# A change to a kernel

A Trainium2 kernel in Tile for eight cores. Each change is traced through the code before it is run; then its result is given, and at the end why.

## The inputs

From the reference program:

~~~python
kernel_name = 'mk_adj_ffn_d1_adj_r2_e00a68'
~~~

The reference program's inputs, by name, type and shape, before any split over the cores:

~~~text
x: bfloat16 [10000, 128]
adj: bfloat16 [10000, 10000]
L0_gnn_item_feat: bfloat16 [10000, 128]
L0_gnn_W_item: bfloat16 [128, 128]
L0_gnn_b_item: bfloat16 [128]
L0_gnn_W_user: bfloat16 [128, 128]
L0_gnn_b_user: bfloat16 [128]
L0_ffn_gate_w: bfloat16 [128, 8]
L0_ffn_gate_b: bfloat16 [8]
L0_ffn_w1: bfloat16 [8, 128, 512]
L0_ffn_b1: bfloat16 [8, 512]
L0_ffn_w2: bfloat16 [8, 512, 128]
L0_ffn_b2: bfloat16 [8, 128]
~~~

## The kernel

This version passes the check below. Lines that stand in the diff are not repeated here, as marked.

~~~python
import concourse.bass as bass
from concourse import mybir
DT = mybir.dt
ACTF = mybir.ActivationFunctionType
OP = mybir.AluOpType
AX = mybir.AxisListType
ET = mybir.EngineType
BF, F32, U32, I32 = DT.bfloat16, DT.float32, DT.uint32, DT.int32
N, D, F, E = 10000, 128, 512, 8
CAP = 1563
Q = 2496
NB = 39
REM = N - 4 * Q
NCH = 10
# ... lines 15 to 21 stand in the diff
    return (1024 * k, 128) if k < 9 else (9216, 98)
def kernel(tc, ins, outs):
    nc = tc.nc
    adj = ins["adj"]
    feat = ins["L0_gnn_item_feat"]
    x = ins["x"]
    out = outs[0]
    pid = nc.sync.snap(nc.sync.partition_id())
    base128 = nc.sync.snap(pid * 128)
    base98 = nc.sync.snap(pid * 98)
    def row_slice(k, lo=0, n=None):
        b, r = rows_of(k)
        return bass.ds((base128 if k < 9 else base98) + (b + lo), r if n is None else n)
    with (
        tc.sbuf_pool(name="const", bufs=1) as cp,
        tc.sbuf_pool(name="nat", bufs=7) as natp,
        tc.sbuf_pool(name="tt", bufs=4) as ttp,
        tc.sbuf_pool(name="work", bufs=2) as wp,
        tc.psum_pool(name="acc", bufs=2) as accp,
        tc.psum_pool(name="f1", bufs=3) as f1p,
        tc.psum_pool(name="y", bufs=1) as yp,
# ... lines 43 to 61 stand in the diff
            k, p = divmod(i, NP)
            t = natp.tile([128, 4, PB * 64], BF, name="nat")
            nats[i] = t
            if k == 9:
                nc.gpsimd.memset(t[:, 3].bitcast(U32), 0)
            for a in range(4):
                cols = slice(a * Q + p * PB * 64, a * Q + (p + 1) * PB * 64)
                P = slice(32 * a, 32 * a + 32)
                if k < 9:
                    nc.sync.dma_start(
                        out=t[P], in_=adj[row_slice(k), cols].rearrange("(g s) c -> s g c", s=32)
                    )
                else:
                    nc.sync.dma_start(
# ... lines 76 to 113 stand in the diff
            es = slice(4 * h, 4 * h + 4)
            nc.sync.dma_start(out=w1[:, es], in_=ins["L0_ffn_w1"][es].rearrange("e d f -> d e f"))
            nc.sync.dma_start(
                out=w2[:, es].rearrange("p e c d -> p e (c d)"),
                in_=ins["L0_ffn_w2"][es].rearrange("e (p c) d -> p e (c d)", c=4),
            )
        onesf = cp.tile([128, 128], F32, name="onesf")
        nc.gpsimd.memset(onesf[:], 1.0)
        idf = cp.tile([128, 128], F32, name="idf")
# ... lines 123 to 143 stand in the diff
        xsT = cp.tile([128, 1024], BF, name="xsT")
        nc.gpsimd.memset(xsT[:], 0.0)
# ... lines 146 to 158 stand in the diff
            if flip[0]:
# ... lines 160 to 204 stand in the diff
            st = wp.tile([128, 6], F32, name="st")
            nc.vector.bn_stats(st[:], src)
            mv = wp.tile([128, 2], F32, name="mv", bufs=4)
            nc.vector.bn_aggr(mv[:], st[:])
            rs = wp.tile([128, 1], F32, name="rs", bufs=4)
# ... lines 210 to 321 stand in the diff
            slot = wp.tile([128, 4], F32, name="slot")
# ... lines 323 to 329 stand in the diff
            nc.vector.tensor_scalar(slot[:, 0:nt], slot[:, 0:nt], -1.0, None, op0=OP.add)
# ... lines 331 to 365 stand in the diff
                if c == 0:
                    hids[e] = wp.tile([128, 4, 512], BF, name="hid")
                p1 = f1p.tile([128, 512], F32, name="f1")
                nc.tensor.matmul(
                    p1[:].shape_from_register(wreg[e]), lhsT=w1[:, e, c::4],
                    rhs=xsE[:, e].shape_from_register(wreg[e]), start=True, stop=True,
                )
                nc.scalar.activation(
                    hids[e][:, c].shape_from_register(areg[e]), p1[:].shape_from_register(areg[e]),
                    ACTF.Relu, bias=b1[:, e, c : c + 1],
                )
            def ff2(e, c):
                if c == 0:
                    pys[e] = yp.tile([128, 512], F32, name="y")
                nc.tensor.matmul(
                    pys[e][:].shape_from_register(wreg[e]), lhsT=w2[:, e, c],
                    rhs=hids[e][:, c].shape_from_register(wreg[e]), start=(c == 0), stop=(c == 3),
                )
                if c == 3:
                    nc.scalar.activation(
                        xsE[:, e].shape_from_register(areg[e]),
                        pys[e][:].shape_from_register(areg[e]), ACTF.Identity, bias=b2T[:, e : e + 1],
                    )
                    ceng.tensor_copy(ysT[:, bass.ds(base[e], 512)], xsE[:, e])
            for e in range(E + 1):
                for c in range(4):
                    if e < E:
# ... lines 393 to 523 stand in the diff
~~~

## The check

Each version is built for the chip and then run in the instruction-level simulator with its race detector on. The run must end, and the outputs must be finite and agree with the reference within bounds. A version can fail by a data race, a semaphore race, a deadlock, NaN or inf, wrong values, a read of memory that it has not written, or a refusal by the build. The simulator fills memory that was never written with NaN and refuses most reads of bytes that still belong to an earlier tile. Tile gives a tile its slot at its first write; tiles of one tag take their slots in the order in which the code first writes them, while other ready work may be reordered; a deadlock over slots is found when the kernel is built.

## Change 1, to the kernel above

~~~diff
--- before.py
+++ after.py
@@ -15,7 +15,10 @@
 NP = 3
 PB = NB // NP
 FMAX = 3.4028234663852886e38
-BATCHES = ((0, 1, 2, 3), (4, 5, 6, 7), (8, 9))
+BATCHES = ((0, 1, 2, 3), (4, 5, 6, 7))
+DENSE = (8, 9)
+NA = 8
+W = 2 * D + 2
 def input_shard_spec():
     return {}
 def rows_of(k):
@@ -43,19 +46,15 @@
         tc.psum_pool(name="tp", bufs=2) as tpp,
         tc.manual_schedule(engines={ET.PE, ET.DVE, ET.Activation, ET.SP}),
     ):
-        wi = cp.tile([128, 128], BF, name="wi")
-        wu = cp.tile([128, 128], BF, name="wu")
-        bi = cp.tile([1, 4, 128], BF, name="bi")
-        frem = cp.tile([REM, 128], BF, name="frem")
-        nc.scalar.dma_start(out=wi[:], in_=ins["L0_gnn_W_item"][:, :])
-        fn = cp.tile([128, NB, 2, D], BF, name="fn", tag="big")
+        fn = cp.tile([128, NB, W], BF, name="fn")
+        nc.gpsimd.memset(fn[:, :, 0:1], 1.0)
+        nc.gpsimd.memset(fn[:, :, W - 1 : W], 1.0)
         def load_f(i):
             b0, b1 = i * PB, (i + 1) * PB
             for a in range(4):
                 src = feat[a * Q : (a + 1) * Q, :].rearrange("(b q e) k -> q b (e k)", q=32, e=2)
                 (nc.scalar if a % 2 else nc.sync).dma_start(
-                    out=fn[32 * a : 32 * a + 32, b0:b1].rearrange("q b e k -> q b (e k)"),
-                    in_=src[:, b0:b1],
+                    out=fn[32 * a : 32 * a + 32, b0:b1, 1 : W - 1], in_=src[:, b0:b1]
                 )
         nats = {}
         def load_nat(i):
@@ -76,38 +75,47 @@
                         out=t[P, 0:3], in_=adj[row_slice(k, 0, 96), cols].rearrange("(g s) c -> s g c", s=32)
                     )
                     nc.sync.dma_start(out=t[32 * a : 32 * a + 2, 3], in_=adj[row_slice(k, 96, 2), cols])
-        load_f(0)
-        load_f(1)
-        load_f(2)
-        load_nat(0)
         xin = cp.tile([128, NCH, D], BF, name="xin")
         rem = cp.tile([128, NCH, REM], BF, name="rem")
         nc.gpsimd.memset(xin[:, 9], 0.0)
         nc.gpsimd.memset(rem[:, 9], 0.0)
+        wi = cp.tile([128, 128], BF, name="wi")
+        wu = cp.tile([128, 128], BF, name="wu")
+        frem = cp.tile([REM, W // 2 + 1], BF, name="frem")
+        nc.gpsimd.memset(frem[:], 0.0)
+        nc.gpsimd.memset(frem[:, 0:1], 1.0)
+        nc.gpsimd.dma_start(out=frem[:, 1 : D + 1], in_=feat[4 * Q : N, :])
+        nc.gpsimd.dma_start(out=wu[:], in_=ins["L0_gnn_W_user"][:, :])
+        nc.gpsimd.dma_start(out=wi[:], in_=ins["L0_gnn_W_item"][:, :])
+        load_nat(0)
+        load_f(0)
+        nc.sync.dma_start(
+            out=rem[:, 0:9],
+            in_=adj[0:9216, 4 * Q : N].rearrange("(k c p) d -> (c p) k d", c=8, p=128)[bass.ds(base128, 128)],
+        )
         nc.sync.dma_start(
             out=xin[:, 0:9],
             in_=x[0:9216, :].rearrange("(k c p) d -> (c p) k d", c=8, p=128)[bass.ds(base128, 128)],
         )
+        load_nat(1)
+        load_f(1)
+        load_nat(2)
+        load_f(2)
         nc.sync.dma_start(out=xin[:98, 9], in_=x[row_slice(9), :])
-        nc.sync.dma_start(
-            out=rem[:, 0:9],
-            in_=adj[0:9216, 4 * Q : N].rearrange("(k c p) d -> (c p) k d", c=8, p=128)[bass.ds(base128, 128)],
-        )
         nc.sync.dma_start(out=rem[:98, 9], in_=adj[row_slice(9), 4 * Q : N])
-        nc.gpsimd.dma_start(out=wu[:], in_=ins["L0_gnn_W_user"][:, :])
-        for i in range(4):
-            nc.gpsimd.dma_start(out=bi[:, i], in_=ins["L0_gnn_b_item"][:].unsqueeze(0))
-        nc.gpsimd.dma_start(out=frem[:], in_=feat[4 * Q : N, :])
-        bu_h = cp.tile([128, 1], BF, name="bu_h")
-        nc.gpsimd.dma_start(out=bu_h[:], in_=ins["L0_gnn_b_user"][:].unsqueeze(1))
+        bias3_h = cp.tile([3, D], BF, name="bias3_h")
+        nc.gpsimd.dma_start(out=bias3_h[0:2], in_=ins["L0_gnn_b_item"][:].partition_broadcast(2))
+        nc.gpsimd.dma_start(out=bias3_h[2:3], in_=ins["L0_gnn_b_user"][:].unsqueeze(0))
         gw_h = cp.tile([128, E], BF, name="gw_h")
         nc.gpsimd.dma_start(out=gw_h[:], in_=ins["L0_ffn_gate_w"][:, :])
-        gb_h = cp.tile([128, E], BF, name="gb_h")
-        nc.gpsimd.dma_start(out=gb_h[:], in_=ins["L0_ffn_gate_b"][:].partition_broadcast(128))
+        gb_h = cp.tile([1, E], BF, name="gb_h")
+        nc.gpsimd.dma_start(out=gb_h[:], in_=ins["L0_ffn_gate_b"][:].unsqueeze(0))
         b1_h = cp.tile([128, E, 4], BF, name="b1_h")
         nc.gpsimd.dma_start(out=b1_h[:], in_=ins["L0_ffn_b1"].rearrange("e (p c) -> p e c", c=4))
         b2_h = cp.tile([E, D], BF, name="b2_h")
         nc.gpsimd.dma_start(out=b2_h[:], in_=ins["L0_ffn_b2"][:, :])
+        b2r = cp.tile([1, E, D], BF, name="b2r")
+        nc.gpsimd.dma_start(out=b2r[:].rearrange("p e d -> p (e d)"), in_=ins["L0_ffn_b2"].rearrange("e d -> (e d)").unsqueeze(0))
         w1 = cp.tile([128, E, F], BF, name="w1")
         w2 = cp.tile([128, E, 4, D], BF, name="w2")
         def load_w(h):
@@ -123,21 +131,21 @@
         nc.gpsimd.affine_select(idf[:], onesf[:], pattern=[[1, 128]], compare_op=OP.is_equal, fill=0.0, base=0, channel_multiplier=-1)
         idb = cp.tile([128, 128], BF, name="idb")
         nc.gpsimd.tensor_copy(idb[:], idf[:])
+        mhalf = cp.tile([128, 1], F32, name="mhalf")
+        nc.gpsimd.memset(mhalf[:], -0.5)
         tri = cp.tile([128, 128], BF, name="tri")
         nc.gpsimd.affine_select(tri[:], onesf[:], pattern=[[1, 128]], compare_op=OP.is_ge, fill=0.0, base=0, channel_multiplier=-1)
         oneb = cp.tile([128, 128], BF, name="oneb")
         nc.gpsimd.memset(oneb[:], 1.0)
-        mhalf = cp.tile([128, 1], F32, name="mhalf")
-        nc.gpsimd.memset(mhalf[:], -0.5)
         ioti = cp.tile([128, 512], I32, name="ioti")
         nc.gpsimd.iota(ioti[:], pattern=[[1, 512]], base=0, channel_multiplier=0)
         iot = cp.tile([128, 512], F32, name="iot")
         nc.gpsimd.tensor_copy(iot[:], ioti[:])
-        bu = cp.tile([128, 1], F32, name="bu")
-        nc.gpsimd.tensor_copy(bu[:], bu_h[:])
+        bias3 = cp.tile([3, D], F32, name="bias3")
+        nc.gpsimd.tensor_copy(bias3[:], bias3_h[:])
         gw = cp.tile([128, E], F32, name="gw")
         nc.gpsimd.tensor_copy(gw[:], gw_h[:])
-        gb = cp.tile([128, E], F32, name="gb")
+        gb = cp.tile([1, E], F32, name="gb")
         nc.gpsimd.tensor_copy(gb[:], gb_h[:])
         b1 = cp.tile([128, E, 4], F32, name="b1")
         nc.gpsimd.tensor_copy(b1[:], b1_h[:])
@@ -146,13 +154,32 @@
         xsE = cp.tile([128, E, 512], BF, name="xsE")
         ysT = cp.tile([128, 1024], BF, name="ysT")
         nc.gpsimd.memset(ysT[:], 0.0)
+        rsT = cp.tile([3, 2, 128], F32, name="rsT")
+        nc.gpsimd.memset(rsT[:], 1.0)
+        KE = NA * E
+        eqm = cp.tile([KE, E], F32, name="eqm")
+        nc.gpsimd.memset(eqm[:], 0.0)
+        for k in range(NA):
+            nc.gpsimd.affine_select(eqm[:], eqm[:], pattern=[[-1, E]], compare_op=OP.not_equal, fill=1.0, base=-E * k, channel_multiplier=1)
+        ltm = cp.tile([KE, NA + 1], F32, name="ltm")
+        nc.gpsimd.affine_select(ltm[:], onesf[:KE, : NA + 1], pattern=[[E, NA + 1]], compare_op=OP.is_gt, fill=0.0, base=0, channel_multiplier=-1)
+        eqk = cp.tile([KE, NA + 1], F32, name="eqk")
+        nc.gpsimd.affine_select(eqk[:], onesf[:KE, : NA + 1], pattern=[[E, NA + 1]], compare_op=OP.is_gt, fill=0.0, base=E, channel_multiplier=-1)
+        nc.gpsimd.tensor_tensor(eqk[:], eqk[:], ltm[:], op=OP.subtract)
+        mlt = cp.tile([KE, NA + 1, E], F32, name="mlt")
+        meq = cp.tile([KE, NA + 1, E], F32, name="meq")
+        for dst, src in ((mlt, ltm), (meq, eqk)):
+            nc.gpsimd.tensor_tensor(
+                dst[:], src[:].unsqueeze(2).to_broadcast([KE, NA + 1, E]),
+                eqm[:].unsqueeze(1).to_broadcast([KE, NA + 1, E]), op=OP.mult,
+            )
+        mk = cp.tile([KE, 16], F32, name="mk")
+        nc.gpsimd.memset(mk[:, 0:8], 1.0)
+        nc.gpsimd.memset(mk[:, 8:16], 0.0)
+        ppid = nc.gpsimd.snap(nc.gpsimd.partition_id())
+        mpid = cp.tile([KE, 8], F32, name="mpid")
+        nc.gpsimd.tensor_copy(mpid[:], mk[:, bass.ds(8 - ppid, 8)])
         tr = nc.tensor.transpose
-        wT = cp.tile([128, 2, 128], BF, name="wT")
-        pw = tpp.tile([128, 1024], BF, name="tp")
-        tr(pw[:, 0:128], wi[:], idb[:])
-        nc.scalar.copy(wT[:, 0], pw[:, 0:128])
-        h = cp.tile([128, NB * 2, D], BF, name="h")
-        fnf = fn[:].rearrange("p b e k -> p (b e) k")
         flip = [0]
         def evac(dst, src):
             flip[0] ^= 1
@@ -160,45 +187,18 @@
                 nc.vector.tensor_copy(dst, src)
             else:
                 nc.scalar.copy(dst, src)
-        groups = [(g0, min(4, 2 * NB - g0)) for g0 in range(0, 2 * NB, 4)]
-        fts = {}
-        def h_transpose(j):
-            g0, n = groups[j]
-            pt = f1p.tile([128, 4, 128], BF, name="f1")
-            for i in range(n):
-                tr(pt[:, i], fnf[:, g0 + i], idb[:])
-            ft = wp.tile([128, 4, 128], BF, name="ft", bufs=3)
-            evac(ft[:, :n], pt[:, :n])
-            fts[j] = ft
-        def h_multiply(j):
-            g0, n = groups[j]
-            ph = tpp.tile([128, 4, 128], F32, name="tp")
-            nc.tensor.matmul(ph[:, :n], lhsT=oneb[0:1, :], rhs=bi[:, :n], start=True, stop=False)
-            for i in range(n):
-                nc.tensor.matmul(ph[:, i], lhsT=fts[j][:, i], rhs=wT[:, 0], start=False, stop=(i == n - 1))
-            evac(h[:, g0 : g0 + n], ph[:, :n])
-        h_transpose(0)
-        h_transpose(1)
-        for j in range(len(groups)):
-            if j + 2 < len(groups):
-                h_transpose(j + 2)
-            h_multiply(j)
-        hrem = cp.tile([REM, D], BF, name="hrem")
-        pr = f1p.tile([128, 1024], BF, name="f1")
-        tr(pr[:, :REM], frem[:], idb[:REM, :REM])
-        frT = wp.tile([128, REM], BF, name="frT")
-        nc.scalar.copy(frT[:], pr[:, :REM])
-        ph = tpp.tile([128, 128], F32, name="tp")
-        nc.tensor.matmul(ph[:REM, :], lhsT=oneb[0:1, :REM], rhs=bi[:, 0], start=True, stop=False)
-        nc.tensor.matmul(ph[:REM, :], lhsT=frT[:], rhs=wT[:, 0], start=False, stop=True)
-        nc.scalar.copy(hrem[:], ph[:REM, :])
-        pw = tpp.tile([128, 1024], BF, name="tp")
-        tr(pw[:, 0:128], wu[:], idb[:])
-        nc.scalar.copy(wT[:, 1], pw[:, 0:128])
+        wiT = cp.tile([128, 128], F32, name="wiT")
+        wuT = cp.tile([128, 128], BF, name="wuT")
         b2T = cp.tile([128, E], F32, name="b2T")
-        pw = tpp.tile([128, 1024], BF, name="tp")
-        tr(pw[:, 0:E], b2_h[:], idb[:E, :E])
-        nc.scalar.copy(b2T[:], pw[:, 0:E])
+        def weights_gen():
+            pw = tpp.tile([128, 1024], BF, name="tp")
+            tr(pw[:, 0:128], wi[:], idb[:])
+            tr(pw[:, 128:256], wu[:], idb[:])
+            tr(pw[:, 256 : 256 + E], b2_h[:], idb[:E, :E])
+            nc.scalar.copy(wiT[:], pw[:, 0:128])
+            nc.scalar.copy(wuT[:], pw[:, 128:256])
+            nc.scalar.copy(b2T[:], pw[:, 256 : 256 + E])
+            yield 1
         xhT = cp.tile([128, NCH, 128], BF, name="xhT")
         remT = cp.tile([REM, NCH, 128], BF, name="remT")
         def ln_stats(src):
@@ -210,112 +210,199 @@
             nc.gpsimd.tensor_scalar(rs[:], mv[:, 1:2], 1e-5, None, op0=OP.add)
             nc.gpsimd.tensor_tensor(rs[:], rs[:], mhalf[:], op=OP.pow)
             return mv, rs
-        def ln_apply(dst, src, mv, rs):
-            nc.vector.tensor_scalar(dst, src, mv[:, 0:1], rs[:], op0=OP.subtract, op1=OP.mult)
+        def rem_step(k):
+            pt = tpp.tile([128, 1024], BF, name="tp")
+            tr(pt[:REM, 128:256], rem[:, k], idb[:])
+            nc.scalar.copy(remT[:, k], pt[:REM, 128:256])
         def prep_gen(k):
             mv, rs = ln_stats(xin[:, k])
-            yield
+            yield 2
             xh = wp.tile([128, D], BF, name="xh")
-            ln_apply(xh[:], xin[:, k], mv, rs)
-            yield
+            nc.gpsimd.tensor_scalar(xh[:], xin[:, k], mv[:, 0:1], rs[:], op0=OP.subtract, op1=OP.mult)
+            yield 14
             pt = tpp.tile([128, 1024], BF, name="tp")
             tr(pt[:, 0:128], xh[:], idb[:])
-            tr(pt[:REM, 128:256], rem[:, k], idb[:])
             nc.scalar.copy(xhT[:, k], pt[:, 0:128])
-            nc.scalar.copy(remT[:, k], pt[:REM, 128:256])
+            yield 1
         x1 = cp.tile([128, NCH, D], F32, name="x1")
         z = cp.tile([128, NCH, D], F32, name="z")
-        xnb = cp.tile([128, NCH, D], BF, name="xnb")
-        oh = cp.tile([128, NCH, 2 * E], BF, name="oh")
+        xnb = cp.tile([128, NA, D], BF, name="xnb")
+        oh = cp.tile([128, 2, NCH, E], BF, name="oh")
+        ohu = cp.tile([128, len(DENSE), E], U32, name="ohu")
         prb = cp.tile([128, NCH], F32, name="prb")
         rank = cp.tile([128, NCH], F32, name="rank")
-        cnt = cp.tile([1, NCH, E], F32, name="cnt")
-        nc.gpsimd.memset(oh[:, 9], 0.0)
+        nc.gpsimd.memset(oh[:, 0, 9], 0.0)
         accs = {}
-        def transpose_piece(i):
-            tt = ttp.tile([128, 4, PB, 32], U32, name="tt")
+        def transpose_piece(i, half):
+            if half == 0:
+                tts[i] = ttp.tile([128, PB, 4, 32], U32, name="tt")
+            b = slice(0, 7) if half == 0 else slice(7, PB)
             nc.vector.transpose(
-                out=tt[:].rearrange("p g b s -> p g (b s)"), in_=nats[i][:].bitcast(U32)
-            )
-            return tt[:].bitcast(BF).rearrange("p g b (s e) -> p g b s e", e=2)
-        def main_gen(i, ttb):
+                out=tts[i][:, b], in_=nats[i][:].bitcast(U32).rearrange("p g (b w) -> p b g w", w=32)[:, b]
+            )
+        tts = {}
+        def main_gen(i):
             k, p = divmod(i, NP)
+            ttb = tts[i][:].bitcast(BF).rearrange("p b g (s e) -> p b (g s) e", e=2)
             if p == 0:
-                accs[k] = accp.tile([128, 4, 32], F32, name="acc")
-                nc.tensor.matmul(accs[k][:], lhsT=wT[:, 1], rhs=xhT[:, k], start=True, stop=False)
-                nc.tensor.matmul(accs[k][:], lhsT=hrem[:], rhs=remT[:, k], start=False, stop=False)
+                accs[k] = accp.tile([128, W // 2 + 1], F32, name="acc")
+                nc.tensor.matmul(accs[k][:], lhsT=remT[:, k], rhs=frem[:], start=True, stop=False)
             for b in range(PB):
                 for e in range(2):
-                    j = 2 * (p * PB + b) + e
+                    j = p * PB + b
                     nc.tensor.matmul(
-                        accs[k][:], lhsT=h[:, j], rhs=ttb[:, :, b, :, e], start=False, stop=(j == 2 * NB - 1)
+                        accs[k][:, e : e + D + 1], lhsT=ttb[:, b, :, e],
+                        rhs=fn[:, j, e * (D + 1) : (e + 1) * (D + 1)],
+                        start=False, stop=(j == NB - 1 and e == 1),
                     )
                 yield
         def post_gen(k):
             r = rows_of(k)[1]
-            gT = wp.tile([128, 128], F32, name="gT")
-            nc.scalar.activation(gT[:], accs[k][:].rearrange("p g s -> p (g s)"), ACTF.Relu, bias=bu[:])
-            yield
+            ag = wp.tile([128, W // 2 + 1], F32, name="ag")
+            nc.scalar.copy(ag[:], accs[k][:])
+            yield 5
+            pa = tpp.tile([128, 256], F32, name="tp")
+            tr(pa[0:2, 128:256], ag[:, 0 : D + 2 : D + 1], idf[:])
+            tr(pa[:, 0:128], ag[:, 1 : D + 1], idf[:])
+            nc.scalar.copy(rsT[0:2, k % 2], pa[0:2, 128:256])
+            agT = wp.tile([128, 128], F32, name="agT")
+            nc.scalar.copy(agT[:], pa[:, 0:128])
+            yield 6
             px = tpp.tile([128, 128], F32, name="tp")
-            tr(px[:], gT[:], idf[:])
-            nc.vector.tensor_tensor(x1[:, k], px[:], xin[:, k], op=OP.add)
+            nc.tensor.matmul(px[:], lhsT=xhT[:, k], rhs=wuT[:], start=True, stop=False)
+            nc.tensor.matmul(px[:], lhsT=rsT[:, k % 2], rhs=bias3[:], start=False, stop=False)
+            nc.tensor.matmul(px[:], lhsT=agT[:], rhs=wiT[:], start=False, stop=True)
+            yield 2
+            nc.vector.scalar_tensor_tensor(x1[:, k], px[:], 0.0, xin[:, k], op0=OP.max, op1=OP.add)
             mv, rs = ln_stats(x1[:, k])
-            yield
+            yield 5
             xn = wp.tile([128, D], F32, name="xn")
-            ln_apply(xn[:], x1[:, k], mv, rs)
-            nc.gpsimd.tensor_copy(xnb[:, k], xn[:])
-            yield
+            nc.vector.tensor_scalar(xn[:], x1[:, k], mv[:, 0:1], rs[:], op0=OP.subtract, op1=OP.mult)
+            if k < NA:
+                nc.gpsimd.tensor_copy(xnb[:, k], xn[:])
+            yield 11
             pn = tpp.tile([128, 128], F32, name="tp")
             tr(pn[:], xn[:], idf[:])
             xnT = wp.tile([128, 128], F32, name="xnT")
             nc.scalar.copy(xnT[:], pn[:])
-            yield
+            if k in DENSE:
+                xnTb = wp.tile([128, 128], BF, name="xnTb")
+                nc.scalar.copy(xnTb[:], pn[:])
+                start(dense_gen(k, xnTb), ("dense", k), 5)
+            yield 6
             pl = tpp.tile([128, 512], F32, name="tp")
-            nc.tensor.matmul(pl[:, 0:E], lhsT=xnT[:], rhs=gw[:], start=True, stop=True)
+            nc.tensor.matmul(pl[:, 0:E], lhsT=xnT[:], rhs=gw[:], start=True, stop=False)
+            nc.tensor.matmul(pl[:, 0:E], lhsT=onesf[0:1, :], rhs=gb[:], start=False, stop=True)
             lg = wp.tile([128, E], F32, name="lg")
-            nc.vector.tensor_tensor(lg[:], pl[:, 0:E], gb[:], op=OP.add)
+            nc.scalar.copy(lg[:], pl[:, 0:E])
+            yield 3
             mx = wp.tile([128, 8], F32, name="mx")
             nc.vector.max(mx[:], lg[:])
             ix = wp.tile([128, 8], U32, name="ix")
             nc.vector.max_index(ix[:], mx[:], lg[:])
             ixf = wp.tile([128, 1], F32, name="ixf")
             nc.vector.tensor_copy(ixf[:], ix[:, 0:1])
-            nc.vector.tensor_scalar(oh[:r, k, 0:E], iot[:r, 0:E], ixf[:r], None, op0=OP.is_equal)
-            nc.vector.tensor_scalar(oh[:r, k, E : 2 * E], iot[:r, 0:E], ixf[:r], None, op0=OP.is_gt)
+            nc.vector.tensor_scalar(oh[:r, 0, k], iot[:r, 0:E], ixf[:r], None, op0=OP.is_equal)
+            if k in DENSE:
+                nc.vector.tensor_scalar(ohu[:, k - NA], iot[:, 0:E], ixf[:], None, op0=OP.is_equal)
+            else:
+                nc.vector.tensor_scalar(oh[:r, 1, k], iot[:r, 0:E], ixf[:r], None, op0=OP.is_gt)
             ng = wp.tile([128, 1], F32, name="ng")
             nc.gpsimd.tensor_scalar(ng[:], mx[:, 0:1], -1.0, None, op0=OP.mult)
-            yield
             ex = wp.tile([128, E], F32, name="ex")
             se = wp.tile([128, 1], F32, name="se")
+            yield 8
             nc.scalar.activation(ex[:], lg[:], ACTF.Exp, bias=ng[:], accum_out=se[:])
+            yield 4
             pc = tpp.tile([128, 512], F32, name="tp")
-            nc.tensor.matmul(pc[:, 0:E], lhsT=tri[:], rhs=oh[:, k, 0:E], start=True, stop=True)
-            nc.tensor.matmul(pc[0:1, 16 : 16 + E], lhsT=oneb[:, 0:1], rhs=oh[:, k, 0:E], start=True, stop=True)
-            nc.scalar.copy(cnt[:, k], pc[0:1, 16 : 16 + E])
+            nc.tensor.matmul(pc[:, 0:E], lhsT=tri[:], rhs=oh[:, 0, k], start=True, stop=True)
+            yield 2
             junk = wp.tile([128, E], F32, name="junk")
             nc.vector.scalar_tensor_tensor(
-                junk[:], pc[:, 0:E], 1.0, oh[:, k, 0:E], op0=OP.mult, op1=OP.mult, accum_out=rank[:, k : k + 1]
+                junk[:], pc[:, 0:E], 1.0, oh[:, 0, k], op0=OP.mult, op1=OP.mult, accum_out=rank[:, k : k + 1]
             )
             nc.vector.reciprocal(prb[:, k : k + 1], se[:])
+        def nan_to_num(dst, yb):
+            fin = wp.tile([128, D], U32, name="fin")
+            nc.vector.tensor_scalar(fin[:], yb, 0.0, 0.0, op0=OP.mult, op1=OP.is_equal)
+            t1 = wp.tile([128, D], F32, name="t1")
+            nc.gpsimd.tensor_scalar(t1[:], yb, FMAX, 1e4, op0=OP.is_gt, op1=OP.mult)
+            t2 = wp.tile([128, D], F32, name="t2")
+            nc.gpsimd.tensor_scalar(t2[:], yb, -FMAX, -1e4, op0=OP.is_lt, op1=OP.mult)
+            nc.gpsimd.tensor_tensor(dst, t1[:], t2[:], op=OP.add)
+            return fin
+        def dense_gen(k, xnTb):
+            last = k == NCH - 1
+            hids, pys = {}, {}
+            ysel = wp.tile([128, D], F32, name="ysel")
+            nc.gpsimd.memset(ysel[:], 0.0)
+            def ff1(e):
+                hids[e] = wp.tile([128, 4, 128], BF, name="hidd", bufs=3)
+                p1 = f1p.tile([128, 512], F32, name="f1")
+                for c in range(4):
+                    nc.tensor.matmul(p1[:, 128 * c : 128 * c + 128], lhsT=w1[:, e, c::4], rhs=xnTb[:], start=True, stop=True)
+                for c in range(4):
+                    src = p1[:, 128 * c : 128 * c + 128]
+                    if c % 2 if last else c == 3:
+                        nc.vector.tensor_scalar(hids[e][:, c], src, b1[:, e, c : c + 1], 0.0, op0=OP.add, op1=OP.max)
+                    else:
+                        nc.scalar.activation(hids[e][:, c], src, ACTF.Relu, bias=b1[:, e, c : c + 1])
+            def ff2(e):
+                if e % 4 == 0:
+                    pys[e // 4] = (yp if e == 0 else tpp).tile([128, 512], F32, name="y" if e == 0 else "tp")
+                    nc.tensor.matmul(
+                        pys[e // 4][:], lhsT=oneb[0:1, :], rhs=b2r[:, e : e + 4].rearrange("p e d -> p (e d)"),
+                        start=True, stop=False,
+                    )
+                py = pys[e // 4][:, D * (e % 4) : D * (e % 4) + D]
+                for c in range(4):
+                    nc.tensor.matmul(py, lhsT=hids[e][:, c], rhs=w2[:, e, c], start=False, stop=(e % 4 == 3 and c == 3))
+            def select(h):
+                for e in range(4 * h, 4 * h + 4):
+                    nc.vector.copy_predicated(
+                        ysel[:], ohu[:, k - NA, e : e + 1].to_broadcast([128, D]), pys[h][:, D * (e % 4) : D * (e % 4) + D]
+                    )
+            ff1(0)
+            yield 3
+            ff1(1)
+            for e in range(2, E):
+                yield 4
+                ff1(e)
+                yield 3
+                ff2(e - 2)
+                if e == 7:
+                    select(0)
+            yield 3
+            ff2(6)
+            yield 3
+            ff2(7)
+            select(1)
+            yb = wp.tile([128, D], F32, name="yb")
+            nc.vector.tensor_scalar(yb[:], ysel[:], prb[:, k : k + 1], None, op0=OP.mult)
+            fin = nan_to_num(z[:, k], yb[:])
+            yield 3
+            nc.vector.copy_predicated(z[:, k], fin[:], yb[:])
         def batch_gen(bi_):
             ks = BATCHES[bi_]
             nt = len(ks)
-            ceng = nc.vector if bi_ == len(BATCHES) - 1 else nc.gpsimd
+            ceng = nc.gpsimd
             T = 128 * nt
             run = wp.tile([128, 4, E], BF, name="run")
-            tot = wp.tile([128, 2 * E], BF, name="tot")
-            nc.gpsimd.tensor_tensor(tot[:], oh[:, ks[0]], oh[:, ks[1]], op=OP.add)
+            tot = wp.tile([128, 2, E], BF, name="tot")
+            nc.gpsimd.tensor_tensor(tot[:], oh[:, :, ks[0]], oh[:, :, ks[1]], op=OP.add)
             for k in ks[2:]:
-                nc.gpsimd.tensor_tensor(tot[:], tot[:], oh[:, k], op=OP.add)
-            nc.gpsimd.tensor_copy(run[:, 0], tot[:, E : 2 * E])
+                nc.gpsimd.tensor_tensor(tot[:], tot[:], oh[:, :, k], op=OP.add)
+            nc.gpsimd.tensor_copy(run[:, 0], tot[:, 1])
             for i in range(1, nt):
-                nc.gpsimd.tensor_tensor(run[:, i], run[:, i - 1], oh[:, ks[i - 1], 0:E], op=OP.add)
+                nc.gpsimd.tensor_tensor(run[:, i], run[:, i - 1], oh[:, 0, ks[i - 1]], op=OP.add)
+            yield 12
             ps = tpp.tile([128, 512], F32, name="tp")
-            nc.tensor.matmul(ps[:, 0 : 2 * E], lhsT=oneb[:], rhs=tot[:], start=True, stop=True)
+            nc.tensor.matmul(ps[:, 0 : 2 * E], lhsT=oneb[:], rhs=tot[:].rearrange("p h e -> p (h e)"), start=True, stop=True)
             nc.tensor.matmul(
                 ps[:, 64 : 64 + nt * E], lhsT=oneb[:], rhs=run[:, 0:nt].rearrange("p i e -> p (i e)"),
                 start=True, stop=True,
             )
+            yield 2
             reg_i = wp.tile([1, 2 * E], I32, name="reg_i")
             nc.vector.tensor_scalar(reg_i[:, 0:E], ps[0:1, 0:E], 1.0, None, op0=OP.max)
             nc.vector.tensor_copy(reg_i[:, E : 2 * E], ps[0:1, E : 2 * E])
@@ -323,7 +410,7 @@
             for i, k in enumerate(ks):
                 junk = wp.tile([128, E], F32, name="junk")
                 nc.vector.scalar_tensor_tensor(
-                    junk[:], ps[:, 64 + i * E : 64 + (i + 1) * E], 1.0, oh[:, k, 0:E],
+                    junk[:], ps[:, 64 + i * E : 64 + (i + 1) * E], 1.0, oh[:, 0, k],
                     op0=OP.mult, op1=OP.mult, accum_out=slot[:, i : i + 1],
                 )
             nc.vector.tensor_tensor(slot[:, 0:nt], slot[:, 0:nt], rank[:, ks[0] : ks[0] + nt], op=OP.add)
@@ -331,35 +418,37 @@
             perm = wp.tile([128, 4, 512], BF, name="perm", bufs=1)
             for i in range(nt):
                 nc.gpsimd.tensor_scalar(perm[:, i, 0:T], iot[:, 0:T], slot[:, i : i + 1], None, op0=OP.is_equal)
-            yield
-            yield
-            _, vals = nc.values_load_multi_w_load_instructions(
-                reg_i[:, :], engines=[ET.PE, ET.Activation, ceng.engine], min_val=0, max_val=512,
-                skip_runtime_bounds_check_because="counts and prefix counts of at most 512 tokens",
+            yield 30
+            why = "counts and prefix counts of at most 512 tokens"
+            _, wid = nc.values_load_multi_w_load_instructions(
+                reg_i[:, 0:E], engines=[ET.PE, ET.Activation], min_val=1, max_val=512, skip_runtime_bounds_check_because=why
+            )
+            _, base = nc.values_load_multi_w_load_instructions(
+                reg_i[:, E : 2 * E], engines=[ceng.engine], min_val=0, max_val=512, skip_runtime_bounds_check_because=why
             )
             wreg, areg = [], []
             for e in range(E):
                 pr_ = nc.tensor.shape_register(8 * bi_ + e)
-                nc.tensor.move_shape([pr_], [[(1, vals[e])]])
+                nc.tensor.move_shape([pr_], [[(1, wid[e])]])
                 ar_ = nc.scalar.shape_register(8 * bi_ + e)
-                nc.scalar.move_shape([ar_], [[(1, vals[e])]])
+                nc.scalar.move_shape([ar_], [[(1, wid[e])]])
                 wreg.append(pr_)
                 areg.append(ar_)
-            base = vals[E : 2 * E]
+            yield 4
             pd = f1p.tile([128, 512], F32, name="f1")
             for i, k in enumerate(ks):
                 nc.tensor.matmul(pd[:, 0:T], lhsT=xnb[:, k], rhs=perm[:, i, 0:T], start=(i == 0), stop=(i == nt - 1))
             nc.scalar.copy(xsT[:, 0:T], pd[:, 0:T])
             for e in range(E):
                 ceng.tensor_copy(xsE[:, e], xsT[:, bass.ds(base[e], 512)])
-            yield
+            yield 3
             permT = wp.tile([128, 4, 4, 128], BF, name="permT", bufs=1)
             for j in range(nt):
                 pt = tpp.tile([128, 1024], BF, name="tp")
                 for i in range(nt):
                     tr(pt[:, 128 * i : 128 * i + 128], perm[:, i, 128 * j : 128 * j + 128], idb[:])
-                evac(permT[:, j, 0:nt].rearrange("p i t -> p (i t)"), pt[:, 0:T])
-                yield
+                nc.scalar.copy(permT[:, j, 0:nt].rearrange("p i t -> p (i t)"), pt[:, 0:T])
+                yield 4
             hids = {}
             pys = {}
             def ff1(e, c):
@@ -393,131 +482,153 @@
                         ff1(e, c)
                     if e > 0:
                         ff2(e - 1, c)
-                    yield
+                    yield 2
+            yield 14
             ys = wp.tile([128, 4, D], BF, name="ys", bufs=1)
             pt = tpp.tile([128, 1024], BF, name="tp")
             for j in range(nt):
                 tr(pt[:, 128 * j : 128 * j + 128], ysT[:, 128 * j : 128 * j + 128], idb[:])
-            evac(ys[:, 0:nt].rearrange("p j d -> p (j d)"), pt[:, 0:T])
-            yield
+            nc.scalar.copy(ys[:, 0:nt].rearrange("p j d -> p (j d)"), pt[:, 0:T])
+            yield 6
             for i, k in enumerate(ks):
                 po = tpp.tile([128, 512], F32, name="tp")
                 for j in range(nt):
                     nc.tensor.matmul(po[:, 0:D], lhsT=permT[:, j, i], rhs=ys[:, j], start=(j == 0), stop=(j == nt - 1))
                 yb = wp.tile([128, D], F32, name="yb")
                 nc.scalar.activation(yb[:], po[:, 0:D], ACTF.Copy, scale=prb[:, k : k + 1])
-                fin = wp.tile([128, D], U32, name="fin")
-                nc.vector.tensor_scalar(fin[:], yb[:], 0.0, 0.0, op0=OP.mult, op1=OP.is_equal)
-                t1 = wp.tile([128, D], F32, name="t1")
-                nc.gpsimd.tensor_scalar(t1[:], yb[:], FMAX, 1e4, op0=OP.is_gt, op1=OP.mult)
-                t2 = wp.tile([128, D], F32, name="t2")
-                nc.gpsimd.tensor_scalar(t2[:], yb[:], -FMAX, -1e4, op0=OP.is_lt, op1=OP.mult)
-                nc.gpsimd.tensor_tensor(z[:, k], t1[:], t2[:], op=OP.add)
-                yield
+                yield 2
+                fin = nan_to_num(z[:, k], yb[:])
+                yield 8
                 nc.vector.copy_predicated(z[:, k], fin[:], yb[:])
-                yield
+                yield 1
+        pos = cp.tile([128, NCH], F32, name="pos")
+        mine = cp.tile([128, NCH, D], BF, name="mine")
+        basA = cp.tile([128, NA + 1, E], F32, name="basA")
+        def positions(k0, n, ready):
+            q = n * E
+            ncol = n + 1 if k0 == 0 else n
+            pq = tpp.tile([128, 512], F32, name="tp")
+            nc.tensor.matmul(pq[:q, 0:1], lhsT=oh[:, 0, k0 : k0 + n].rearrange("p k e -> p (k e)"), rhs=oneb[:, 0:1], start=True, stop=True)
+            cnt = wp.tile([KE, 1], F32, name="cnt")
+            nc.scalar.copy(cnt[:q], pq[:q, 0:1])
+            allc = cp.tile([q, 8, 1], F32, name=f"allc{k0}")
+            with tc.collective(replica_groups=[list(range(8))], shared_outs=[allc[:]], sems=1) as cc:
+                (recv,) = cc.sems
+                cc.remote_dma_broadcast_einops(allc[:], cnt[:q], remote_sem=recv, repeat="R p f -> S p R f")
+                cc.wait_inc(recv, 16, acquire=[allc[:]])
+            yield ready
+            tl = wp.tile([KE, 2], F32, name="tl")
+            junk = wp.tile([KE, 8], F32, name="junk8")
+            al = allc[:].rearrange("p c f -> p (c f)")
+            nc.vector.tensor_reduce(tl[:q, 0:1], al, axis=AX.X, op=OP.add)
+            nc.vector.scalar_tensor_tensor(junk[:q], al, 1.0, mpid[:q], op0=OP.mult, op1=OP.mult, accum_out=tl[:q, 1:2])
+            R = wp.tile([KE, NA + 1, E], F32, name="R")
+            nc.vector.tensor_scalar(R[:q, :ncol], mlt[:q, :ncol], tl[:q, 0:1], None, op0=OP.mult)
+            nc.vector.scalar_tensor_tensor(R[:q, :ncol], meq[:q, :ncol], tl[:q, 1:2], R[:q, :ncol], op0=OP.mult, op1=OP.add)
+            yield 6
+            pb = tpp.tile([128, 512], F32, name="tp")
+            nc.tensor.matmul(
+                pb[:, 0 : ncol * E], lhsT=onesf[:q, :], rhs=R[:q, :ncol].rearrange("p k e -> p (k e)"), start=True, stop=True
+            )
+            yield 2
+            bs = basA if k0 == 0 else wp.tile([128, NCH - NA, E], F32, name="bsB", bufs=1)
+            pbv = pb[:, 0 : ncol * E].rearrange("p (k e) -> p k e", e=E)
+            if k0 == 0:
+                nc.vector.tensor_copy(bs[:], pbv)
+            else:
+                nc.vector.tensor_tensor(bs[:], pbv, basA[:, NA : NA + 1].to_broadcast([128, n, E]), op=OP.add)
+            ohs = wp.tile([128, NA, E], F32, name="ohs", bufs=1)
+            ks = slice(k0, k0 + n)
+            nc.vector.tensor_tensor(ohs[:, :n], oh[:, 0, ks], bs[:, :n], op=OP.mult)
+            nc.vector.tensor_reduce(pos[:, ks], ohs[:, :n], axis=AX.X, op=OP.add)
+            nc.vector.tensor_tensor(pos[:, ks], pos[:, ks], rank[:, ks], op=OP.add)
+            nc.vector.tensor_scalar(pos[:, ks], pos[:, ks], float(CAP), None, op0=OP.is_le)
+            yield 1
+        def finish_gen(ks):
+            for k in ks:
+                nc.vector.scalar_tensor_tensor(mine[:, k], z[:, k], pos[:, k : k + 1], x1[:, k], op0=OP.mult, op1=OP.add)
+                yield 1
+        def send(k0, n):
+            every = cp.tile([128, 8, n, D], BF, name=f"every{k0}")
+            with tc.collective(replica_groups=[list(range(8))], shared_outs=[every[:]], sems=1) as cc:
+                (recv,) = cc.sems
+                cc.remote_dma_broadcast_einops(
+                    every[:].rearrange("p c k d -> p c (k d)"), mine[:, k0 : k0 + n].rearrange("p k d -> p (k d)"),
+                    remote_sem=recv, repeat="R p f -> S p R f",
+                )
+                cc.wait_inc(recv, 16, acquire=[every[:]])
+            yield 1
+            for k in range(k0, k0 + n):
+                b, r = rows_of(k)
+                (nc.sync if k % 2 else nc.scalar).dma_start(
+                    out=out[b : b + 8 * r, :].rearrange("(c p) d -> p c d", p=r), in_=every[:r, :, k - k0]
+                )
         NI = NCH * NP
-        for k in range(2):
-            for _ in prep_gen(k):
-                pass
-        coarse, fine = [], []
-        def advance(lst):
-            for g in list(lst):
-                try:
-                    next(g)
-                except StopIteration:
-                    lst.remove(g)
-                    done(g)
-        tags = {}
-        def done(g):
-            kind, n = tags.pop(id(g))
+        active, flags, keep = [], set(), []
+        def start(g, tag, delay=1):
+            keep.append(g)
+            active.append([delay, g, tag])
+        def tick():
+            for it in list(active):
+                it[0] -= 1
+                if it[0] <= 0:
+                    try:
+                        it[0] = next(it[1]) or 1
+                    except StopIteration:
+                        active.remove(it)
+                        done(it[2])
+        def done(tag):
+            flags.add(tag)
+            kind, n = tag
             if kind == "post":
-                for bi_, ks in enumerate(BATCHES):
-                    if n == ks[-1] and bi_ < len(BATCHES) - 1:
-                        start(fine, batch_gen(bi_), ("batch", bi_))
-        keep = []
-        def start(lst, g, tag):
-            tags[id(g)] = tag
-            keep.append(g)
-            lst.append(g)
-        LOOK = 5
-        for i in range(1, LOOK):
+                for b_, ks in enumerate(BATCHES):
+                    if n == ks[-1]:
+                        start(batch_gen(b_), ("batch", b_))
+                if n == NA - 1:
+                    start(positions(0, NA, 60), ("pos", 0))
+                if n == NCH - 1:
+                    start(positions(NA, NCH - NA, 1), ("pos", 1))
+            if kind in ("batch", "pos", "dense"):
+                for b_, ks in enumerate(BATCHES):
+                    if {("batch", b_), ("pos", 0)} <= flags and ("fin0", b_) not in flags:
+                        flags.add(("fin0", b_))
+                        start(finish_gen(ks), ("fin", b_))
+                if {("pos", 1)} | {("dense", k) for k in DENSE} <= flags and "fin1" not in flags:
+                    flags.add("fin1")
+                    start(finish_gen(DENSE), ("fin", "dense"))
+            if kind == "fin":
+                if {("fin", b_) for b_ in range(len(BATCHES))} <= flags and "sendA" not in flags:
+                    flags.add("sendA")
+                    start(send(0, NA), ("sent", 0))
+                if n == "dense":
+                    start(send(NA, NCH - NA), ("sent", 1))
+        LOOK = 6
+        for i in range(3, LOOK):
             load_nat(i)
-        ttbs = {0: transpose_piece(0)}
+        rem_step(0)
+        start(weights_gen(), ("w", 0), 20)
+        for i in range(1):
+            transpose_piece(i, 0)
+            transpose_piece(i, 1)
         for i in range(NI):
             k, p = divmod(i, NP)
             if i + LOOK < NI:
                 load_nat(i + LOOK)
-            if i == 3:
+            if i == 2:
                 load_w(0)
-            if i == 5:
+            if i == 4:
                 load_w(1)
-            if p == 0 and k + 2 < NCH:
-                start(coarse, prep_gen(k + 2), ("prep", k + 2))
+            if p == 1:
+                start(prep_gen(k), ("prep", k))
+                if k + 1 < NCH:
+                    rem_step(k + 1)
             if i + 1 < NI:
-                ttbs[i + 1] = transpose_piece(i + 1)
-            for _ in main_gen(i, ttbs.pop(i)):
-                advance(fine)
+                transpose_piece(i + 1, 0)
+            for s, _ in enumerate(main_gen(i)):
+                if s == 5 and i + 1 < NI:
+                    transpose_piece(i + 1, 1)
+                tick()
             if p == NP - 1:
-                start(coarse, post_gen(k), ("post", k))
-            advance(coarse)
-        while coarse or fine:
-            advance(coarse)
-            advance(fine)
-        allc = cp.tile([1, 8, NCH * E], F32, name="allc")
-        with tc.collective(replica_groups=[list(range(8))], shared_outs=[allc[:]], sems=1) as cc:
-            (recv,) = cc.sems
-            cc.remote_dma_broadcast_einops(
-                allc[:], cnt[:].rearrange("p k e -> p (k e)"), remote_sem=recv, repeat="R p f -> S p R f"
-            )
-            cc.wait_inc(recv, 16, acquire=[allc[:]])
-        for _ in batch_gen(len(BATCHES) - 1):
-            pass
-        tot = cp.tile([1, NCH, E], F32, name="tot")
-        nc.vector.tensor_reduce(
-            tot[:].rearrange("p k e -> p (k e)"), allc[:].rearrange("p c f -> p f c"), axis=AX.X, op=OP.add
-        )
-        vpid = nc.vector.snap(nc.vector.partition_id())
-        mk = cp.tile([1, 16], F32, name="mk")
-        nc.vector.memset(mk[:, 0:8], 1.0)
-        nc.vector.memset(mk[:, 8:16], 0.0)
-        mpid = cp.tile([1, 8], F32, name="mpid")
-        nc.vector.tensor_copy(mpid[:], mk[:, bass.ds(8 - vpid, 8)])
-        lowm = cp.tile([1, 8, NCH * E], F32, name="lowm")
-        nc.vector.tensor_tensor(lowm[:], allc[:], mpid[:].unsqueeze(2).to_broadcast([1, 8, NCH * E]), op=OP.mult)
-        bs = cp.tile([1, NCH, E], F32, name="bs")
-        nc.vector.tensor_reduce(
-            bs[:].rearrange("p k e -> p (k e)"), lowm[:].rearrange("p c f -> p f c"), axis=AX.X, op=OP.add
-        )
-        pre = cp.tile([1, NCH, E], F32, name="pre")
-        nc.vector.memset(pre[:, 0], 0.0)
-        for k in range(1, NCH):
-            nc.vector.tensor_tensor(pre[:, k], pre[:, k - 1], tot[:, k - 1], op=OP.add)
-        nc.vector.tensor_tensor(bs[:], bs[:], pre[:], op=OP.add)
-        pbs = tpp.tile([128, 512], F32, name="tp")
-        nc.tensor.matmul(
-            pbs[:, 0 : NCH * E], lhsT=onesf[0:1, :], rhs=bs[:].rearrange("p k e -> p (k e)"), start=True, stop=True
-        )
-        ohs = cp.tile([128, NCH, E], F32, name="ohs")
-        nc.vector.tensor_tensor(
-            ohs[:], oh[:, :, 0:E], pbs[:, 0 : NCH * E].rearrange("p (k e) -> p k e", e=E), op=OP.mult
-        )
-        pos = cp.tile([128, NCH], F32, name="pos")
-        nc.vector.tensor_reduce(pos[:], ohs[:], axis=AX.X, op=OP.add)
-        nc.vector.tensor_tensor(pos[:], pos[:], rank[:], op=OP.add)
-        nc.vector.tensor_scalar(pos[:], pos[:], float(CAP), None, op0=OP.is_le)
-        mine = cp.tile([128, NCH * D], BF, name="mine")
-        for k in range(NCH):
-            nc.vector.scalar_tensor_tensor(
-                mine[:, k * D : (k + 1) * D], z[:, k], pos[:, k : k + 1], x1[:, k], op0=OP.mult, op1=OP.add
-            )
-        every = cp.tile([128, 8, NCH * D], BF, name="every", tag="big")
-        with tc.collective(replica_groups=[list(range(8))], shared_outs=[every[:]], sems=1) as cc:
-            (recv,) = cc.sems
-            cc.remote_dma_broadcast_einops(every[:], mine[:], remote_sem=recv, repeat="R p f -> S p R f")
-            cc.wait_inc(recv, 16, acquire=[every[:]])
-        for c in range(8):
-            ev = every[:, c].rearrange("p (k d) -> p k d", d=D)
-            eng = nc.sync if c % 2 else nc.scalar
-            eng.dma_start(out=out[0:9216, :].rearrange("(k c p) d -> c p k d", c=8, p=128)[c], in_=ev[:, 0:9])
-            eng.dma_start(out=out[9216 + 98 * c : 9216 + 98 * c + 98, :], in_=ev[:98, 9])
+                start(post_gen(k), ("post", k))
+        while active:
+            tick()
~~~

### Trace

1. The diff in order.
- Constants: `BATCHES` loses (8, 9), which become `DENSE`; `NA = 8`; `W = 2*D+2 = 258`.
- Loads: `fn` becomes [128, 39, 258] with two columns of ones; `frem` becomes [16, 130]; `bias3_h`, `b2r` and a one-row `gb_h` are new.
- Constants on GpSimd: `rsT`, `eqm`, `ltm`, `eqk`, `mlt`, `meq`, `mpid`.
- The `h` product is removed; `weights_gen`, `rem_step` and `prep_gen` with tick counts come in.
- The main loop aggregates raw features into a 130-column `acc`; `post_gen` applies the weights.
- `dense_gen` is new, with tags `hidd`, `f1`, `y` and `tp`; `batch_gen` gets tick counts.
- `positions`, `finish_gen`, `send` and a `tick` scheduler replace the tail.

2. Is the new aggregation aligned? A row of `fn` is 1, f0 (128), f1 (128), 1. For e=0 `rhs=fn[:, j, 0:129]` goes to `accs[k][:, 0:129]`; for e=1 columns 129:258 go to 1:130. Columns 1..128 sum features and columns 0 and 129 sum degrees. The `frem` matmul with `start=True` names all 130 columns of 128 partitions, so every bit is set before the others add. The last stop is at j=38, e=1. The arithmetic holds.

3. Does the transpose still match? `tts` is [128, 13, 4, 32] words, written in blocks 0..6 and 7..12. `lhsT=ttb[:, b, :, e]` gives [128, 128] with step 2. Block 7's first use is at s=7 of the following piece, and the second half was issued at s=5 of the piece before. Written before read.

4. Do the biases arrive? `ag[:, 0 : D+2 : D+1]` picks columns 0 and 129, transposed to `pa[0:2]`, then into `rsT[0:2]`; row 2 stays 1.0. Against `bias3` rows (b_item, b_item, b_user) this is degree times b_item plus b_user. `wiT` is the transpose of `wi`, as was `wT[:, 0]`. `scalar_tensor_tensor` takes one PSUM input, `px`, and one SBUF input, which the Trainium skill's one-PSUM-tensor rule for VectorE allows. Values agree.

5. Are the new constants written before their reads? `weights_gen` runs at tick 20, `post_gen(0)` starts after 39 ticks. `prep_gen(k)` starts at p=1 and ends its transpose 16 ticks after its first trip, before `post_gen(k)`. `rem_step(k+1)` precedes the main loop of k+1. All in order.

6. PSUM pools: acc 2, f1 3, y 1, tp 2, so eight banks, the whole of PSUM. `y` has a single slot: `tc.psum_pool(name="y", bufs=1)`. Two generators now use it: the batch by `pys[e] = yp.tile([128, 512], F32, name="y")`, and `dense_gen` by `(yp if e == 0 else tpp).tile(... name="y" if e == 0 ...)`. Can their lifetimes interleave on PE, whose order is fixed by `manual_schedule`? The ticks need counting.

7. Each `main_gen` yields 13 times, so a row block k takes 39 ticks. Call tick 1 the first tick after i=23, the end of k=7. `post_gen(7)` steps at 1, 6, 12, 14, 19, 30, 36, 39, 47, 51 and 53, where it ends. `done` starts `batch_gen(1)`; `list(active)` is a copy, so it first runs at 54. Its steps: 54, 66 (`yield 12`), 68, 98 (`yield 30`), 102, 105, then the four `permT` trips at 105, 109, 113, 117, and the expert loop from 121 with `yield 2`. `ff2(0, 0)` comes at e=1, c=0, so 121 + 8 = 129. `ff2(7, 3)` comes at 191.

8. `post_gen(8)` starts at 40; its `pn` step is at 69, and `start(dense_gen(...), ..., 5)` gives a first run at 74. Within a dense run the offsets are: ff1(0) 0, ff1(1) 3, ff1(2) 7, ff2(0) 10, ff2(1) 17, ff2(2) 24, ff2(3) 31, ff2(4) 38, ff2(5) and `select(0)` 45, ff2(7) and `select(1)` 51. Its y tile is open from 84 to 119, before the batch's first at 129. This pair does not clash.

9. `post_gen(9)` starts after i=29, first step at 79, `pn` at 108, dense first run at 113. Its y tile is first written at 123 by the bias matmul in `ff2(0)`, then by `ff2(1)` at 130, `ff2(2)` at 137, `ff2(3)` at 144, and last read by `select(0)` on DVE at 158. The batch's `ff2(0, 0)` at 129 makes the first write of another y tile, between 123 and 130.

10. Does anything release the slot? The dense tile is freed only after all its accessors, among them the PE matmuls of ticks 130 to 144 and four `copy_predicated` reads at 158. The batch matmul of tick 129 stands ahead of those on PE and must have the only slot. PE cannot pass it, so the later dense matmuls never issue, `select(0)` never reads, and the slot never frees. Could the two be separate tags? Both pass `name="y"`; even as separate slots they would need nine banks. The cycle stands.

11. Remaining places. The other dense bank is a `tp` tile, open 112 to 125 for k=8; `permT` pieces at 113 and 117 and `pb` at 120 to 122 use the second `tp` slot one after another, so no second cycle appears there. The `hidd` tag has three buffers and each `ff2` trails its `ff1` by two experts; dense 9 begins its first `hidd` at 113, while 8's experts 6 and 7 (109, 116) are read at 122 and 125. Expert 5's read at 119 precedes the next first write, ff1(1) of k=9 at 116? It does not: by 116 the tag has seen 8's 5, 6, then 9's 0 (113), 8's 7 (116) and 9's 1 (116). The write at 113 takes the slot of 4, whose `ff2(4)` is at 112; the next, at 116, needs 5's slot, read by `ff2(5)` at 119 on PE. An ACT or DVE write waiting on a PE read that stands behind PE matmuls of ff1 needing f1 slots is a second tight place of the same kind.

12. SBUF: `h` (19,968 bytes) leaves, `fn` is 20,124, the two `every` tiles are 16,384 and 4,096; growth is small.

13. Ranking: the y-slot cycle is fixed by tick counts and PE program order, so it arises on every schedule, and is met when slots are assigned at the build. The `hidd` place points to the same class. The forecast is a deadlock, with the batch's `ff2(0, 0)` waiting for the slot of dense block 9.

Verdict before the run: it deadlocks (chance of passing: 7 in 100).

### Result

The version deadlocked.

~~~text
concourse.bass_interp.DeadlockException: Deadlock detected!
Tile tp_2655 (needed by I-2656, InstMatmult from kernel.py::530) is waiting for a slot of tag 'tp' (without tag= or offset=, a tile's tag is its name) of pool 'tp' (bufs=2); all of that tag's slots are held by tp_2573, tp_2629.
Tile hidd_2619 (needed by I-2625, InstActivation from kernel.py::349) is waiting for a slot of tag 'hidd' (without tag= or offset=, a tile's tag is its name) of pool 'work' (bufs=3); all of that tag's slots are held by hidd_2563, hidd_2587, hidd_2609.
If the tiles on a line above must be live at the same time, raise bufs= for their tag or give some of them another tag.
Core 0, ins I-2626, InstTensorScalarPtr from kernel.py::347 deadlocked waiting for instruction I-2625, InstActivation from kernel.py::349 to complete in instruction I-2626
Core 0, ins I-2627, InstActivation from kernel.py::349 deadlocked waiting for instruction I-2626, InstTensorScalarPtr from kernel.py::347 to complete in instruction I-2627
Core 0, ins I-2627, InstActivation from kernel.py::349 deadlocked waiting for instruction I-2625, InstActivation from kernel.py::349 to start in instruction I-2627
Core 0, ins I-2628, InstTensorScalarPtr from kernel.py::347 deadlocked waiting for instruction I-2625, InstActivation from kernel.py::349 to complete in instruction I-2628
Core 0, ins I-2628, InstTensorScalarPtr from kernel.py::347 deadlocked waiting for instruction I-2626, InstTensorScalarPtr from kernel.py::347 to start in instruction I-2628
Core 0, ins I-2634, InstTensorCopy from kernel.py::450 deadlocked waiting for instruction I-2627, InstActivation from kernel.py::349 to start in instruction I-2634
Core 0, ins I-2636, InstMax from kernel.py::300 deadlocked waiting for instruction I-2628, InstTensorScalarPtr from kernel.py::347 to start in instruction I-2636
Core 0, ins I-2638, InstMaxIndex from kernel.py::302 deadlocked waiting for instruction I-2636, InstMax from kernel.py::300 to complete in instruction I-2638
[cut]
~~~

## Trying a fix

In the cut message, `hidd_2619` is block 9's `ff1(1)` at tick 116 (odd `c` on VectorE). Its slots belong to block 8's expert 6 (2563), block 9's expert 0 (2587) and block 8's expert 7 (2609). The first release is block 8's `ff2(6)`, tick 122. Before it on PE stands I-2656, the `pb` matmul of tick 120, wanting `tp`: 2573 is block 8's second output tile, open until 125; 2629 is the `permT` piece of 117, whose copy I-2634 stands behind I-2627 on ScalarE. `dense_gen` closed this cycle. Step 10's `y` clash (123 against 129) lies behind it. Needed: dense runs that share no `hidd`, and outputs outside `y` and `tp`. The `acc` banks are free by then; a later start costs no SBUF, unlike more buffers.

~~~diff
--- before.py
+++ after.py
@@ -289,5 +289,5 @@
                 xnTb = wp.tile([128, 128], BF, name="xnTb")
                 nc.scalar.copy(xnTb[:], pn[:])
-                start(dense_gen(k, xnTb), ("dense", k), 5)
+                start(dense_gen(k, xnTb), ("dense", k), 5 if k == NA else 20)
             yield 6
             pl = tpp.tile([128, 512], F32, name="tp")
@@ -350,5 +350,5 @@
             def ff2(e):
                 if e % 4 == 0:
-                    pys[e // 4] = (yp if e == 0 else tpp).tile([128, 512], F32, name="y" if e == 0 else "tp")
+                    pys[e // 4] = accp.tile([128, 512], F32, name="acc")
                     nc.tensor.matmul(
                         pys[e // 4][:], lhsT=oneb[0:1, :], rhs=b2r[:, e : e + 4].rearrange("p e d -> p (e d)"),
~~~

Block 9 now first runs at 128, after block 8's `ff2(7)` at 125, so three `hidd` buffers suffice. The two `acc` slots serve writes at 84, 112, 138 and 166, each after a release at 40, 79, 119 or 125. `y` is left to the batches, and no long-lived tile remains in `tp`. PSUM stays at eight banks and SBUF does not grow. The main risk is a value or race fault that the deadlock kept unseen. Chance of passing: 77 in 100.

The patched version passed the check.

The run confirms that both waits are gone and that the values hold in the simulator; the patched version was not run on a chip. The patch cures the fault. It gives up the overlap of the two dense blocks: block 9 starts at tick 128 instead of 113. Neither hunk was tested alone, and the `y` clash was only counted. The start at 20 rests on present tick counts, so any change to `dense_gen`'s yields needs a recount.

## Why change 1 failed

The rule that decides the case comes from the message and the code. A slot stays taken until its tile's last access has run, and `manual_schedule` keeps each listed engine in program order. A wait for a release that stands later in the program is harmless only while no queue leads back to the waiter; here PE and Activation led back to each other.

Before the change there was no dense work. `batch_gen` took its expert outputs from `y` alone, and no tile of `tp` stayed open across several experts.

On a chip. The build stops while the instructions are being ordered, so no program exists and nothing reaches a chip.

The trace in hindsight. The outcome was reached by a wrong main cause: steps 9 and 10 rest on the `y` slot at tick 129, but the build stopped with `pb`, tick 120. Recounted, that `y` overlap (123 to 158 against 129) does follow from the code but no run showed it; the patched version lacks it, since the dense outputs use `acc`, whose two banks are free by then, so no ninth bank is needed.

Step 11 is false in "so no second cycle appears there": `pb` waits on the 117 tile, whose copy is behind dense 9's evacuations. Its "the next first write, ff1(1) of k=9 at 116" is dense 8's `ff1(7)`; dense 9's `ff1(1)` needs expert 6's slot, read at 122. It still named `hidd` as tight, without closing the cycle. Step 13 is false in ranking the `y` cycle as met first.

To carry over. When generators that share small tile tags are interleaved by tick counts under a fixed engine order, list every tag's open tiles at each tick and follow each slot's last reader through its own queue across tags, not one tag at a time.
